# A change to a kernel

A Trainium2 kernel in Tile for eight cores. Each change is traced through the code before it is run; then its result is given, and at the end why.

## The inputs

From the reference program:

~~~python
kernel_name = 'mk_sandwich_d1_jaxref_r8_7b3f67'
_drawn_inputs = setup_float32
def setup_float32(seed: int=0):
    np.random.seed(seed)
    _w = jnp.asarray
    def _L0_attn_setup():
        import jax, jax.numpy as jnp
        import numpy as np
        B, S, D, H, HD = (2, 256, 128, 16, 64)
        key = jax.random.key(0)
        ks = jax.random.split(key, 5)
        sc = 1.0 / np.sqrt(D)
        return {'x': jax.random.normal(ks[0], (B, S, D), jnp.float32), 'Wq': jax.random.normal(ks[1], (D, H, HD), jnp.float32) * sc, 'bq': jnp.zeros((H, HD), jnp.float32), 'Wk': jax.random.normal(ks[2], (D, H, HD), jnp.float32) * sc, 'bk': jnp.zeros((H, HD), jnp.float32), 'Wv': jax.random.normal(ks[3], (D, H, HD), jnp.float32) * sc, 'bv': jnp.zeros((H, HD), jnp.float32), 'Wo': jax.random.normal(ks[4], (H, HD, D), jnp.float32) * (1.0 / np.sqrt(H * HD)), 'bo': jnp.zeros((D,), jnp.float32)}
    _L0_attn_in = _L0_attn_setup()
    def _L0_ffn_setup():
        import jax, jax.numpy as jnp
        import numpy as np
        D_MODEL, D_FF, RANK = (128, 512, 32)
        B, S = (4, 512)
        key = jax.random.key(0)
        ks = jax.random.split(key, 7)
        return {'x': jax.random.normal(ks[0], (B, S, D_MODEL), dtype=jnp.float32), 'U1': jax.random.normal(ks[1], (D_MODEL, RANK), dtype=jnp.float32) * 0.02, 'V1': jax.random.normal(ks[2], (RANK, D_FF), dtype=jnp.float32) * 0.02, 'b1': jnp.zeros((D_FF,), dtype=jnp.float32), 'U2': jax.random.normal(ks[3], (D_FF, RANK), dtype=jnp.float32) * 0.02, 'V2': jax.random.normal(ks[4], (RANK, D_MODEL), dtype=jnp.float32) * 0.02, 'b2': jnp.zeros((D_MODEL,), dtype=jnp.float32)}
    _L0_ffn_in = _L0_ffn_setup()
    _d = {'L0_attn_x': _L0_attn_in['x'], 'L0_attn_Wq': _L0_attn_in['Wq'], 'L0_attn_bq': _L0_attn_in['bq'], 'L0_attn_Wk': _L0_attn_in['Wk'], 'L0_attn_bk': _L0_attn_in['bk'], 'L0_attn_Wv': _L0_attn_in['Wv'], 'L0_attn_bv': _L0_attn_in['bv'], 'L0_attn_Wo': _L0_attn_in['Wo'], 'L0_attn_bo': _L0_attn_in['bo'], 'L0_ffn_U1': _L0_ffn_in['U1'], 'L0_ffn_V1': _L0_ffn_in['V1'], 'L0_ffn_b1': _L0_ffn_in['b1'], 'L0_ffn_U2': _L0_ffn_in['U2'], 'L0_ffn_V2': _L0_ffn_in['V2'], 'L0_ffn_b2': _L0_ffn_in['b2']}
    _x0 = _d['L0_attn_x']
    _d['L0_attn_x'] = jax.random.normal(jax.random.fold_in(jax.random.key(0), 1), (2, 2048, 128), dtype=_x0.dtype)
    del _x0
    return _d
def setup_float32(seed=0):
    import zlib
    import numpy as np
    out = dict(_drawn_inputs(seed))
    spreads = {'L0_attn_bq': (0.0, 0.269),
     'L0_attn_bk': (0.0, 0.8),
     'L0_attn_bv': (0.0, 0.1),
     'L0_attn_bo': (0.0, 0.1),
     'L0_ffn_b1': (0.0, 0.408),
     'L0_ffn_b2': (0.0, 0.1)}
    factors = {'L0_ffn_U1': 8.0, 'L0_ffn_V1': 8.0, 'L0_ffn_U2': 3.36, 'L0_ffn_V2': 2.795}
    for name, (base, spread) in spreads.items():
        noise = np.random.default_rng([zlib.crc32(name.encode()), seed]).standard_normal(out[name].shape)
        drawn = base * np.exp(spread * noise) if base else spread * noise
        out[name] = jnp.asarray(drawn.astype(out[name].dtype))
    for name, factor in factors.items():
        out[name] = (out[name] * factor).astype(out[name].dtype)
    return out
def setup_inputs():
    return {k: jnp.asarray(v).astype(jnp.bfloat16) for k, v in setup_float32(0).items()}
~~~

## The kernel

This version passes the check below. Lines that stand in the diff are not repeated here, as marked.

~~~python
import concourse.bass as bass
import concourse.tile as tile
from concourse import mybir
from concourse.masks import make_identity
F32 = mybir.dt.float32
BF16 = mybir.dt.bfloat16
I32 = mybir.dt.int32
OP = mybir.AluOpType
AF = mybir.ActivationFunctionType
AX = mybir.AxisListType
EPS = 1e-5
NB, S, D, H, HD, FF = 2, 2048, 128, 16, 64, 512
# ... lines 13 to 19 stand in the diff
        "L0_attn_Wq": (None, heads, None),
        "L0_attn_Wk": (None, heads, None),
        "L0_attn_Wv": (None, heads, None),
        "L0_attn_bq": (heads, None),
        "L0_attn_bk": (heads, None),
        "L0_attn_bv": (heads, None),
    }
# ... lines 27 to 192 stand in the diff
        for n in range(4):
# ... lines 194 to 402 stand in the diff
~~~

## The check

Each version is built for the chip and then run in the instruction-level simulator with its race detector on. The run must end, and the outputs must be finite and agree with the reference within bounds. A version can fail by a data race, a semaphore race, a deadlock, NaN or inf, wrong values, a read of memory that it has not written, or a refusal by the build. The simulator fills memory that was never written with NaN and refuses most reads of bytes that still belong to an earlier tile. Tile gives a tile its slot at its first write; tiles of one tag take their slots in the order in which the code first writes them, while other ready work may be reordered; a deadlock over slots is found when the kernel is built. The race detector takes semaphore waits and drains, with what follows from them, as order. Queue order serves between TensorE's matmuls and transposes, except in the row-tile case below; on another engine it does not order a compute instruction's write after an earlier compute instruction's read, whatever the distance. It also counts as data races, when nothing orders them, two engines on one PSUM bank and 32-partition quadrant, reads included; two matmuls from different row tiles of one tiling mode into one bank and quadrant; and two Pool instructions in which different Q7 cores both read or both write the same 16 partitions, the cores being counted from each operand's start partition. A wait on an engine's compute instruction covers its earlier compute instructions. Most reads of SBUF or PSUM bytes last written under another tensor's name are refused, padding included.

## Change 1, to the kernel above

~~~diff
--- before.py
+++ after.py
@@ -13,7 +13,8 @@
 QB = 512
 NT = S // QB
 KT = S // 128
-MAGIC = 1597463007.0
+NCH = NB * NT
+NF = NCH // 2
 def input_shard_spec():
     heads = ("core_a", "core_b", "hbm")
     return {
@@ -27,166 +28,189 @@
 class Kernel:
     def __init__(self, tc, ins, out):
         self.tc, self.nc, self.ins, self.out = tc, tc.nc, ins, out
-    def norm_stats(self, srcs, n, parts, tag):
-        nc, sm = self.nc, self.small
-        v = nc.vector
-        st = sm.tile([128, n, 6], F32, name="st", tag="st" + tag)
-        for i, s in enumerate(srcs):
-            v.bn_stats(st[:parts, i, :], s)
-        return self.norm_from_stats(st, n, parts, tag)
-    def norm_from_stats(self, st, n, parts, tag):
-        nc, sm = self.nc, self.small
-        v = nc.vector
-        t = sm.tile([128, 8, n], F32, name="lnw", tag="lnw" + tag)
-        def c(i):
-            return t[:parts, i, :]
-        me, m2e, mo, m2o = (st[:parts, :, k] for k in (1, 2, 4, 5))
-        v.tensor_tensor(c(0), me, mo, OP.add)
-        v.tensor_tensor(c(1), me, mo, OP.subtract)
-        v.scalar_tensor_tensor(c(2), m2e, 128.0 * EPS, m2o, OP.add, OP.add)
-        v.scalar_tensor_tensor(c(3), c(1), 0.25, c(1), OP.mult, OP.mult)
-        v.scalar_tensor_tensor(c(4), c(2), 1.0 / 128.0, c(3), OP.mult, OP.add)
-        ve = c(4)
-        v.tensor_scalar(c(5).bitcast(I32), ve.bitcast(I32), 1, None, OP.arith_shift_right)
-        v.tensor_scalar(c(6).bitcast(I32), c(5).bitcast(I32), -1.0, MAGIC, OP.mult, OP.add)
-        y = c(6)
-        for k in range(2):
-            v.scalar_tensor_tensor(c(1), y, -0.5, y, OP.mult, OP.mult)
-            v.tensor_tensor(c(2), c(1), ve, OP.mult)
-            v.scalar_tensor_tensor(y, c(2), 1.5, y, OP.add, OP.mult)
-        v.scalar_tensor_tensor(c(7), c(0), -0.5, y, OP.mult, OP.mult)
-        return c(6), c(7)
     def build(self):
-        tc, nc = self.tc, self.nc
+        tc = self.tc
         with (
             tc.sbuf_pool(name="consts", bufs=1) as self.const,
             tc.sbuf_pool(name="acts", bufs=1) as self.acts,
             tc.sbuf_pool(name="work", bufs=2) as self.work,
-            tc.sbuf_pool(name="small", bufs=2) as self.small,
-            tc.sbuf_pool(name="pp", bufs=10) as self.pp,
-            tc.sbuf_pool(name="tree", bufs=3) as self.tree,
+            tc.sbuf_pool(name="small", bufs=3) as self.small,
+            tc.sbuf_pool(name="pp", bufs=18) as self.pp,
+            tc.sbuf_pool(name="tree", bufs=6) as self.tree,
             tc.psum_pool(name="ps_s", bufs=2) as self.ps_s,
             tc.psum_pool(name="ps_acc", bufs=1) as self.ps_acc,
             tc.psum_pool(name="ps_m", bufs=2) as self.ps_m,
         ):
-            self.load_consts()
-            self.attention()
-    def load_consts(self):
+            with tc.manual_schedule():
+                self.attention()
+    def load_x(self, eng, b, g):
+        t = self.const.tile([128, 4, D], BF16, name=f"xg{b}_{g}")
+        eng.dma_start(
+            out=t[:], in_=self.ins["L0_attn_x"][b, g * QB : (g + 1) * QB, :].rearrange("(p n) d -> p n d", n=4)
+        )
+        self.xg[b, g] = t
+    def load_first(self):
         nc, const, ins = self.nc, self.const, self.ins
-        x = ins["L0_attn_x"]
-        self.xg = {}
-        engs = [nc.sync, nc.scalar]
-        for g in range(NT):
-            t = const.tile([128, 4, D], BF16, name=f"xg0_{g}")
-            engs[g % 2].dma_start(out=t[:], in_=x[0, g * QB : (g + 1) * QB, :].rearrange("(p n) d -> p n d", n=4))
-            self.xg[0, g] = t
-            if g == 0:
-                self.w = {}
-                for i, nm in enumerate(("q", "k", "v")):
-                    wt = const.tile([128, 128], BF16, name=f"w{nm}")
-                    engs[(i + 1) % 2].dma_start(out=wt[:], in_=ins["L0_attn_W" + nm].rearrange("d h k -> d (h k)"))
-                    self.w[nm] = wt
-        self.bqk = {}
-        for nm in ("q", "k"):
+        self.xg, self.w, self.bqk = {}, {}, {}
+        def weight(eng, nm):
+            wt = const.tile([128, 128], BF16, name=f"w{nm}")
+            eng.dma_start(out=wt[:], in_=ins["L0_attn_W" + nm].rearrange("d h k -> d (h k)"))
+            self.w[nm] = wt
+        def bias(eng, nm):
             bt = const.tile([128, 1], BF16, name=f"b{nm}")
-            nc.gpsimd.dma_start(out=bt[:], in_=ins["L0_attn_b" + nm].rearrange("h (k o) -> (h k) o", o=1))
+            eng.dma_start(out=bt[:], in_=ins["L0_attn_b" + nm].rearrange("h (k o) -> (h k) o", o=1))
             self.bqk[nm] = bt
+        self.load_x(nc.sync, 0, 0)
+        weight(nc.scalar, "k")
+        weight(nc.scalar, "q")
+        bias(nc.sync, "k")
+        bias(nc.sync, "q")
+        self.load_x(nc.scalar, 0, 1)
         self.rows = const.tile([1, 128 + 128 + 128 + 512], BF16, name="rows")
         self.bv = self.rows[:, 0:128]
         self.bo = self.rows[:, 128:256]
         self.b2 = self.rows[:, 256:384]
         self.b1 = self.rows[:, 384:896]
-        nc.gpsimd.dma_start(out=self.bv, in_=ins["L0_attn_bv"].rearrange("(o h) k -> o (h k)", o=1))
-        nc.gpsimd.dma_start(out=self.bo, in_=ins["L0_attn_bo"].rearrange("(o k) -> o k", o=1))
-        nc.gpsimd.dma_start(out=self.b2, in_=ins["L0_ffn_b2"].rearrange("(o k) -> o k", o=1))
-        nc.gpsimd.dma_start(out=self.b1, in_=ins["L0_ffn_b1"].rearrange("(o k) -> o k", o=1))
+        weight(nc.scalar, "v")
+        nc.sync.dma_start(out=self.bv, in_=ins["L0_attn_bv"].rearrange("(o h) k -> o (h k)", o=1))
+        self.load_x(nc.sync, 0, 2)
+        self.load_x(nc.sync, 0, 3)
+        for g in range(NT):
+            self.load_x(nc.sync, 1, g)
+    def first_consts(self):
+        nc, const = self.nc, self.const
         self.ident = const.tile([128, 128], BF16, name="ident")
         make_identity(nc, self.ident[:])
+        self.nhalf = const.tile([128, 16], F32, name="nhalf")
+        nc.gpsimd.memset(self.nhalf[:], -0.5)
         self.ones = const.tile([1, 128], BF16, name="ones")
-        nc.vector.memset(self.ones[:], 1.0)
-        for g in range(NT):
-            t = const.tile([128, 4, D], BF16, name=f"xg1_{g}")
-            nc.sync.dma_start(out=t[:], in_=x[1, g * QB : (g + 1) * QB, :].rearrange("(p n) d -> p n d", n=4))
-            self.xg[1, g] = t
-        self.wo = const.tile([128, 8, D], BF16, name="wo")
-        nc.gpsimd.dma_start(out=self.wo[:], in_=ins["L0_attn_Wo"].rearrange("(r h) k m -> (h k) r m", h=2))
+        nc.gpsimd.memset(self.ones[:], 1.0)
+        self.onec = const.tile([128, 1], BF16, name="onec")
+        nc.gpsimd.memset(self.onec[:], 1.0)
+    def load_late(self):
+        nc, const, ins = self.nc, self.const, self.ins
+        q = nc.sync
+        self.wo0 = const.tile([128, 8, D], BF16, name="wo0")
+        q.dma_start(out=self.wo0[:], in_=ins["L0_attn_Wo"].rearrange("(r h) k m -> (h k) r m", h=2))
+        q.dma_start(out=self.bo, in_=ins["L0_attn_bo"].rearrange("(o k) -> o k", o=1))
+        q.dma_start(out=self.b2, in_=ins["L0_ffn_b2"].rearrange("(o k) -> o k", o=1))
+        q.dma_start(out=self.b1, in_=ins["L0_ffn_b1"].rearrange("(o k) -> o k", o=1))
         self.u1 = const.tile([128, 32], BF16, name="u1")
-        nc.gpsimd.dma_start(out=self.u1[:], in_=ins["L0_ffn_U1"][:, :])
+        q.dma_start(out=self.u1[:], in_=ins["L0_ffn_U1"][:, :])
         self.v1 = const.tile([32, FF], BF16, name="v1")
-        nc.gpsimd.dma_start(out=self.v1[:], in_=ins["L0_ffn_V1"][:, :])
+        q.dma_start(out=self.v1[:], in_=ins["L0_ffn_V1"][:, :])
         self.u2 = const.tile([128, 4, 32], BF16, name="u2")
-        nc.gpsimd.dma_start(out=self.u2[:], in_=ins["L0_ffn_U2"].rearrange("(f p) r -> p f r", p=128))
-        self.v2 = const.tile([32, D], BF16, name="v2")
-        nc.gpsimd.dma_start(out=self.v2[:], in_=ins["L0_ffn_V2"][:, :])
-        self.onehot = const.tile([128, 16, 16], BF16, name="onehot")
-        nc.gpsimd.memset(self.onehot[:], 0.0)
-        for i in range(16):
-            nc.gpsimd.memset(self.onehot[:, i, i : i + 1], 1.0)
-        self.pick = const.tile([16, 8, 2, 64], BF16, name="pick")
-        idv = self.ident[0:16, 0:16].rearrange("k (n h) -> k n h", h=2).unsqueeze(3).broadcast_to([16, 8, 2, 64])
-        nc.vector.tensor_copy(self.pick[:], idv)
-        pid = nc.gpsimd.partition_id()
-        xr = x.rearrange("b (t s p) d -> (b t) s p d", s=8, p=64)
-        self.rounds = [(0, 1), (2, 3), (4, 5), (6,), (7,)]
-        self.xo = const.tile([128, len(self.rounds), D], BF16, name="xo")
-        for r, chs in enumerate(self.rounds):
-            for cc, ch in enumerate(chs):
-                nc.gpsimd.dma_start(
-                    out=self.xo[cc * 64 : cc * 64 + 64, r, :],
-                    in_=xr[ch, bass.ds(pid, 1), :, :].rearrange("s p d -> (s p) d"),
-                )
+        q.dma_start(out=self.u2[:], in_=ins["L0_ffn_U2"].rearrange("(f p) r -> p f r", p=128))
+        self.v20 = const.tile([32, D], BF16, name="v20")
+        q.dma_start(out=self.v20[:], in_=ins["L0_ffn_V2"][:, :])
+        pid = q.partition_id()
+        xr = ins["L0_attn_x"].rearrange("b (t s p) d -> (b t) s p d", s=8, p=64)
+        self.xo = const.tile([128, NF, D], BF16, name="xo")
+        for ch in range(NCH):
+            f, cc = divmod(ch, 2)
+            q.dma_start(
+                out=self.xo[cc * 64 : cc * 64 + 64, f, :],
+                in_=xr[ch, bass.ds(pid, 1), :, :].rearrange("s p d -> (s p) d"),
+            )
+    def grab(self):
+        while self.held >= 2:
+            yield
+        self.held += 1
+    def drop(self):
+        self.held -= 1
     def mm_tile(self, shape, dtype, name):
         return self.ps_m.tile(shape, dtype, name=name, tag="m")
-    def prep_ffn_weights(self):
+    def centred(self, src, shape, name):
         nc, const = self.nc, self.const
+        dst = const.tile(shape, BF16, name=name)
+        n = shape[1] if len(shape) == 3 else 1
+        m = const.tile([shape[0], n, 1], F32, name=name + "m")
+        s3 = src if len(shape) == 3 else src.unsqueeze(1)
+        d3 = dst[:] if len(shape) == 3 else dst[:].unsqueeze(1)
+        nc.vector.tensor_reduce(out=m[:, :, 0], in_=s3, op=OP.add, axis=AX.X)
+        nc.vector.scalar_tensor_tensor(
+            d3, m[:].broadcast_to([shape[0], n, D]), -1.0 / D, s3, OP.mult, OP.add
+        )
+        return dst
+    def prep_weights(self):
+        nc, const = self.nc, self.const
+        self.wo = self.centred(self.wo0[:], [128, 8, D], "wo")
+        yield
+        self.v2 = self.centred(self.v20[:], [32, D], "v2")
+        self.bo_c = self.centred(self.bo, [1, D], "boc")
+        self.b2_c = self.centred(self.b2, [1, D], "b2c")
+        yield
+        yield from self.grab()
         ps = self.mm_tile([32, 5, 128], BF16, "pt")
         nc.tensor.transpose(ps[:, 0, :], self.u1[:], self.ident[:])
         for f in range(4):
             nc.tensor.transpose(ps[:, 1 + f, :], self.u2[:, f, :], self.ident[:])
         ut = const.tile([32, 5, 128], BF16, name="ut")
+        yield
         nc.vector.tensor_copy(ut[:], ps[:])
+        self.drop()
+        yield
+        yield
         self.w1 = const.tile([128, FF], BF16, name="w1")
+        yield from self.grab()
         ps = self.mm_tile([128, FF], F32, "pw1")
         nc.tensor.matmul(ps[:], lhsT=ut[:, 0, :], rhs=self.v1[:], start=True, stop=True)
+        yield
         nc.vector.tensor_copy(self.w1[:], ps[:])
+        self.drop()
+        yield from self.grab()
         self.w2 = const.tile([128, 4, D], BF16, name="w2")
         ps = self.mm_tile([128, 4, D], F32, "pw2")
         for f in range(4):
             nc.tensor.matmul(ps[:, f, :], lhsT=ut[:, 1 + f, :], rhs=self.v2[:], start=True, stop=True)
+        yield
         nc.vector.tensor_copy(self.w2[:], ps[:])
-    def alloc_batch(self, b):
-        a = self.acts
-        self.xnT = a.tile([128, S], BF16, name=f"xnT{b}")
-        self.qT = getattr(self, "qT", {})
-        self.kT = getattr(self, "kT", {})
-        self.vv = getattr(self, "vv", {})
-        self.xnTs = getattr(self, "xnTs", {})
-        self.xnTs[b] = self.xnT
-        for g in range(NT):
-            self.qT[b, g] = a.tile([128, QB], BF16, name=f"qT{b}_{g}")
-            self.kT[b, g] = a.tile([128, QB], BF16, name=f"kT{b}_{g}")
-            self.vv[b, g] = a.tile([128, 4, 128], BF16, name=f"v{b}_{g}")
-    def ln_groups(self, b, gs):
-        srcs = [self.xg[b, g][:, n, :] for g in gs for n in range(4)]
-        r, nb = self.norm_stats(srcs, len(srcs), 128, f"x{len(srcs)}")
-        for i, g in enumerate(gs):
-            xn = self.work.tile([128, 4, D], BF16, name="xn", tag="xn")
-            for n in range(4):
-                k = i * 4 + n
-                self.nc.gpsimd.tensor_scalar(
-                    xn[:, n, :], self.xg[b, g][:, n, :], r[:, k : k + 1], nb[:, k : k + 1], OP.mult, OP.add
-                )
-            ps = self.mm_tile([128, 4, 128], BF16, "pxT")
-            for n in range(4):
-                self.nc.tensor.transpose(ps[:, n, :], xn[:, n, :], self.ident[:])
-            dst = self.xnTs[b][:, g * QB : (g + 1) * QB].rearrange("d (p n) -> d n p", n=4)
-            self.nc.vector.tensor_copy(dst, ps[:])
+        self.drop()
+    def norm_stats(self, srcs, parts, tag):
+        nc, sm, v = self.nc, self.small, self.nc.vector
+        n = len(srcs)
+        st = sm.tile([128, n, 6], F32, name="st", tag="st" + tag)
+        mv = sm.tile([128, n, 2], F32, name="mv", tag="mv" + tag)
+        r = sm.tile([128, 2, n], F32, name="rs", tag="rs" + tag)
+        for i, s in enumerate(srcs):
+            v.bn_stats(st[:parts, i, :], s)
+        for i in range(n):
+            v.bn_aggr(mv[:parts, i, :], st[:parts, i, :])
+        v.tensor_scalar(r[:parts, 0, :], mv[:parts, :, 1], EPS, None, OP.add)
+        nc.gpsimd.tensor_tensor(r[:parts, 1, :], r[:parts, 0, :], self.nhalf[:parts, :n], OP.pow)
+        return mv[:parts, :, 0], r[:parts, 1, :]
+    def group_stats(self, b, g):
+        xg = self.xg[b, g]
+        self.st[b, g] = self.norm_stats([xg[:, n, :] for n in range(4)], 128, "x")
+    def group_norm(self, b, g, eng):
+        mean, r = self.st[b, g]
+        xn = self.work.tile([128, 4, D], BF16, name="xn", tag="xn", bufs=4)
+        for n in range(4):
+            eng.tensor_scalar(
+                xn[:, n, :], self.xg[b, g][:, n, :], mean[:, n : n + 1], r[:, n : n + 1], OP.subtract, OP.mult
+            )
+        self.xn[b, g] = xn
+    def group_T(self, b, g):
+        ps = self.mm_tile([128, 4, 128], BF16, "pxT")
+        for n in range(4):
+            self.nc.tensor.transpose(ps[:, n, :], self.xn[b, g][:, n, :], self.ident[:])
+        return ps
+    def group_T_evac(self, b, g, ps):
+        dst = self.xnT[b][:, g * QB : (g + 1) * QB].rearrange("d (p n) -> d n p", n=4)
+        self.nc.vector.tensor_copy(dst, ps[:])
     def proj_qk(self, b, g, nm):
-        nc = self.nc
+        ps = self.mm_tile([128, QB], F32, "pqk")
+        self.nc.tensor.matmul(
+            ps[:], lhsT=self.w[nm][:], rhs=self.xnT[b][:, g * QB : (g + 1) * QB], start=True, stop=True
+        )
+        return ps
+    def proj_qk_evac(self, b, g, nm, ps, on_act=False):
         dst = (self.qT if nm == "q" else self.kT)[b, g]
-        ps = self.mm_tile([128, QB], F32, "pqk")
-        nc.tensor.matmul(ps[:], lhsT=self.w[nm][:], rhs=self.xnTs[b][:, g * QB : (g + 1) * QB], start=True, stop=True)
-        nc.vector.tensor_scalar(dst[:], ps[:], self.bqk[nm][:], None, OP.add)
+        self.ready.add((nm, b, g))
+        if on_act:
+            self.nc.scalar.activation(dst[:], ps[:], AF.Identity, bias=self.bqk[nm][:], scale=1.0)
+        else:
+            self.nc.vector.tensor_scalar(dst[:], ps[:], self.bqk[nm][:], None, OP.add)
     def proj_v(self, b, g):
         nc = self.nc
         ps = self.mm_tile([128, 4, 128], F32, "pv")
@@ -194,209 +218,359 @@
             nc.tensor.matmul(ps[:, n, :], lhsT=self.ones[:], rhs=self.bv, start=True, stop=False)
             k = g * 4 + n
             nc.tensor.matmul(
-                ps[:, n, :], lhsT=self.xnTs[b][:, k * 128 : (k + 1) * 128], rhs=self.w["v"][:], start=False, stop=True
+                ps[:, n, :], lhsT=self.xnT[b][:, k * 128 : (k + 1) * 128], rhs=self.w["v"][:], start=False, stop=True
             )
-        nc.vector.tensor_copy(self.vv[b, g][:], ps[:])
-    def qk(self, ch, j):
+        return ps
+    def group(self, b, g, q_too=True):
+        if (b, g) not in self.st:
+            self.group_stats(b, g)
+            yield
+        if (b, g) not in self.xn:
+            self.group_norm(b, g, self.nc.gpsimd)
+            yield
+            yield
+        yield from self.grab()
+        ps = self.group_T(b, g)
+        self.group_T_evac(b, g, ps)
+        self.drop()
+        yield
+        yield from self.grab()
+        ps = self.proj_qk(b, g, "k")
+        self.proj_qk_evac(b, g, "k", ps)
+        self.drop()
+        yield from self.grab()
+        ps = self.proj_v(b, g)
+        yield
+        self.nc.vector.tensor_copy(self.vv[b, g][:], ps[:])
+        self.ready.add(("v", b, g))
+        self.drop()
+        yield
+        if q_too:
+            yield from self.group_q(b, g)
+    def group_q(self, b, g):
+        yield from self.grab()
+        ps = self.proj_qk(b, g, "q")
+        yield
+        self.proj_qk_evac(b, g, "q", ps)
+        self.drop()
+    def qk_mm(self, s, ch, j, h, m):
+        b, t = divmod(ch, NT)
+        k = self.kT[b, j // 4]
+        c0 = (j % 4) * 128 + 64 * m
+        hs = slice(64 * h, 64 * h + 64)
+        self.nc.tensor.matmul(
+            s[64 * m : 64 * m + 64, h, :],
+            lhsT=k[hs, c0 : c0 + 64],
+            rhs=self.qT[b, t][hs, :],
+            start=True,
+            stop=True,
+            tile_position=(64 * h, 64 * m),
+        )
+    def av_mm(self, acc, ch, j, p, h, m):
+        v = self.vv[ch // NT, j // 4]
+        ms = slice(64 * m, 64 * m + 64)
+        hs = slice(64 * h, 64 * h + 64)
+        self.nc.tensor.matmul(
+            acc[m][hs, :],
+            lhsT=v[ms, j % 4, hs],
+            rhs=p[ms, h, :],
+            start=(j == 0),
+            stop=(j == KT - 1),
+            tile_position=(64 * m, 64 * h),
+        )
+    def den_mm(self, den, leaves, t):
+        n = len(leaves)
+        for k in (2 * t, 2 * t + 1):
+            for i, lf in enumerate(leaves):
+                self.nc.tensor.matmul(
+                    den[:, k : k + 1],
+                    lhsT=lf[:, k % 2, t * 128 : t * 128 + 128],
+                    rhs=self.onec[:],
+                    start=i == 0,
+                    stop=i == n - 1,
+                )
+    def scale_rows(self, den):
         nc = self.nc
-        b, t = divmod(ch, NT)
-        s = self.ps_s.tile([128, 2, QB], F32, name="s", tag="s")
-        k = self.kT[b, j // 4]
-        c0 = (j % 4) * 128
-        for m in range(2):
-            for h in range(2):
-                hs = slice(64 * h, 64 * h + 64)
-                nc.tensor.matmul(
-                    s[64 * m : 64 * m + 64, h, :],
-                    lhsT=k[hs, c0 + 64 * m : c0 + 64 * m + 64],
-                    rhs=self.qT[b, t][hs, :],
-                    start=True,
-                    stop=True,
-                    tile_position=(64 * h, 64 * m),
-                )
-        return s
-    def av(self, ch, j, p, acc):
+        rd = self.small.tile([128, 8], BF16, name="rd", tag="rd")
+        with nc.allow_low_precision("softmax denominators feed a bf16 product"):
+            nc.vector.reciprocal(rd[:], den[:])
+        rx = self.small.tile([128, 8, 64], BF16, name="rx", tag="rx")
+        nc.vector.tensor_copy(rx[:], rd[:].unsqueeze(2).broadcast_to([128, 8, 64]))
+        return rx
+    def spread(self, rd):
+        rb = self.mm_tile([128, 4, 128], F32, "rb")
+        for t in range(4):
+            self.nc.tensor.matmul(
+                rb[:, t, :],
+                lhsT=rd[:, 2 * t : 2 * t + 2, :].rearrange("p h c -> p (h c)"),
+                rhs=self.ident[:],
+                start=True,
+                stop=True,
+            )
+        return rb
+    def finish(self, ch, acc):
         nc = self.nc
-        b = ch // NT
-        v = self.vv[b, j // 4]
-        for h in range(2):
-            for m in range(2):
-                ms = slice(64 * m, 64 * m + 64)
-                hs = slice(64 * h, 64 * h + 64)
-                nc.tensor.matmul(
-                    acc[m][hs, :],
-                    lhsT=v[ms, j % 4, hs],
-                    rhs=p[ms, h, :],
-                    start=(j == 0),
-                    stop=(j == KT - 1),
-                    tile_position=(64 * m, 64 * h),
-                )
-    def finish_chunk(self, ch, acc, leaves):
+        a0 = self.work.tile([128, QB], F32, name="a0", tag="a0")
+        nc.vector.tensor_copy(a0[:], acc[0][:])
+        o = self.work.tile([128, QB], F32, name="o", tag="o")
+        nc.vector.tensor_tensor(o[:], acc[1][:], a0[:], OP.add)
+        yield
+        while len(self.leaves[ch]) < 4 or self.u < self.leaf_at[ch] + 4:
+            yield
+        yield from self.grab()
+        den = self.mm_tile([128, 8], F32, "den")
+        for t in range(4):
+            self.den_mm(den, self.leaves[ch], t)
+            if t % 2:
+                yield
+        rd = self.scale_rows(den)
+        self.drop()
+        yield
+        yield from self.grab()
+        rb = self.spread(rd)
+        yield
+        ot = self.work.tile([128, 8, 64], BF16, name="ot", tag="ot")
+        nc.vector.tensor_tensor(
+            ot[:].rearrange("p s c -> p (s c)"), rb[:].rearrange("p t c -> p (t c)"), o[:], OP.mult
+        )
+        self.drop()
+        yield
+        self.exchange(ch, ot)
+        if ch % 2 == 1:
+            for _ in range(4):
+                yield
+            yield from self.ffn(ch // 2)
+    def exchange(self, ch, ot):
+        f, cc = divmod(ch, 2)
+        sem = self.cc.sems[ch]
+        self.cc.remote_dma_broadcast_einops(
+            self.recv[f][:, :, cc * 64 : cc * 64 + 64], ot[:], remote_sem=sem, rearrange="R q S c -> S q R c"
+        )
+        self.cc.wait_inc(sem, 16, acquire=[self.recv[f][:, :, cc * 64 : cc * 64 + 64]])
+    def ffn(self, f, tail=False):
         nc = self.nc
-        v = nc.vector
-        a0 = self.work.tile([128, QB], F32, name="a0", tag="a0")
-        v.tensor_copy(a0[:], acc[0][:])
-        o = self.work.tile([128, QB], F32, name="o", tag="o")
-        v.tensor_tensor(o[:], acc[1][:], a0[:], OP.add)
-        den = self.mm_tile([16, 64], F32, "den")
-        n_mm = 16 * len(leaves)
-        i = 0
-        for q in range(8):
-            for h in range(2):
-                for lf in leaves:
-                    nc.tensor.matmul(
-                        den[:],
-                        lhsT=self.onehot[:, 2 * q + h, :],
-                        rhs=lf[:, h, q * 64 : q * 64 + 64],
-                        start=(i == 0),
-                        stop=(i == n_mm - 1),
-                    )
-                    i += 1
-        rd = self.small.tile([16, 64], BF16, name="rd", tag="rd")
-        with nc.allow_low_precision("softmax denominators feed a bf16 product"):
-            v.reciprocal(rd[:], den[:])
-        rb = self.mm_tile([128, 8, 64], F32, "rb")
-        for q in range(8):
-            nc.tensor.matmul(rb[:, q, :], lhsT=self.pick[:, q, :, :].rearrange("k h d -> k (h d)"), rhs=rd[:], start=True, stop=True)
-        r, cc = next((r, chs.index(ch)) for r, chs in enumerate(self.rounds) if ch in chs)
-        if cc == 0:
-            n = 64 * len(self.rounds[r])
-            self.ot[r] = self.work.tile([128, 8, n], BF16, name=f"ot{n}", tag=f"ot{n}")
-        v.tensor_tensor(
-            self.ot[r][:, :, cc * 64 : cc * 64 + 64], rb[:], o[:].rearrange("p (s c) -> p s c", s=8), OP.mult
-        )
-        return r, cc == len(self.rounds[r]) - 1
-    def exchange(self, r):
-        tc, nc = self.tc, self.nc
-        n = 64 * len(self.rounds[r])
-        recv = self.work.tile([128, 8, n], BF16, name=f"recv{r}", tag=f"recv{r}", bufs=1)
-        with tc.collective(replica_groups=[list(range(8))], shared_outs=[recv[:]], sems=1) as cc:
-            inc = cc.remote_dma_broadcast_einops(
-                recv[:], self.ot[r][:], remote_sem=cc.sems[0], rearrange="R q S c -> S q R c"
-            )
-            cc.wait_inc(cc.sems[0], 16, acquire=[recv[:]])
-        return recv
-    def ffn(self, r, recv):
-        nc = self.nc
-        v = nc.vector
-        n = 64 * len(self.rounds[r])
+        v, g = nc.vector, nc.gpsimd
+        n = 128
+        recv = self.recv[f]
+        yield from self.grab()
         y = self.mm_tile([n, D], F32, "y")
-        nc.tensor.matmul(y[:], lhsT=self.ones[:, :n], rhs=self.bo, start=True, stop=False)
+        nc.tensor.matmul(y[:], lhsT=self.ones[:, :n], rhs=self.bo_c[:], start=True, stop=False)
         for c in range(8):
             nc.tensor.matmul(y[:], lhsT=recv[:, c, :], rhs=self.wo[:, c, :], start=False, stop=(c == 7))
-        rs, nb = self.norm_stats([y[:]], 1, n, "f")
+        yield
+        _, rs = self.norm_stats([y[:]], n, "f")
+        yield
         x1 = self.work.tile([128, D], F32, name="x1", tag="x1")
-        v.tensor_scalar(x1[:n, :], y[:], rs, nb, OP.mult, OP.add)
-        v.tensor_tensor(x1[:n, :], x1[:n, :], self.xo[:n, r, :], OP.add)
-        rs, nb = self.norm_stats([x1[:n, :]], 1, n, "f")
+        v.scalar_tensor_tensor(x1[:], y[:], rs, self.xo[:, f, :], OP.mult, OP.add)
+        self.drop()
+        mean, rs = self.norm_stats([x1[:]], n, "f")
+        yield
         xn = self.work.tile([128, D], BF16, name="xn2", tag="xn2")
-        v.tensor_scalar(xn[:n, :], x1[:n, :], rs, nb, OP.mult, OP.add)
+        v.tensor_scalar(xn[:], x1[:], mean, rs, OP.subtract, OP.mult)
+        yield
+        yield from self.grab()
         pt = self.mm_tile([128, n], BF16, "pt2")
-        nc.tensor.transpose(pt[:], xn[:n, :], self.ident[:n, :n])
-        xnT = self.work.tile([128, n], BF16, name="xn2T", tag=f"xn2T{n}")
+        nc.tensor.transpose(pt[:], xn[:], self.ident[:])
+        xnT = self.work.tile([128, n], BF16, name="xn2T", tag="xn2T")
+        yield
         v.tensor_copy(xnT[:], pt[:])
+        self.drop()
+        yield
+        yield from self.grab()
         u = self.mm_tile([128, 4, n], F32, "u")
-        for f in range(4):
-            fs = slice(f * 128, f * 128 + 128)
-            nc.tensor.matmul(u[:, f, :], lhsT=self.b1[:, fs], rhs=self.ones[:, :n], start=True, stop=False)
-            nc.tensor.matmul(u[:, f, :], lhsT=self.w1[:, fs], rhs=xnT[:], start=False, stop=True)
-        uh = self.work.tile([128, 4, n], F32, name="uh", tag=f"uh{n}")
-        v.tensor_scalar(uh[:], u[:], 0.5, None, OP.mult)
-        z = self.work.tile([128, 4, n], F32, name="z", tag=f"z{n}")
-        g = nc.gpsimd
-        g.tensor_tensor(z[:], uh[:], uh[:], OP.mult)
-        c = 0.7978845608028654
-        g.tensor_scalar(z[:], z[:], 8 * 0.044715 * c, 2 * c, OP.mult, OP.add)
-        g.tensor_tensor(z[:], z[:], uh[:], OP.mult)
-        nc.scalar.activation(z[:], z[:], AF.Tanh)
-        gl = self.work.tile([128, 4, n], BF16, name="gl", tag=f"gl{n}")
-        v.scalar_tensor_tensor(gl[:], z[:], 1.0, uh[:], OP.add, OP.mult)
+        for k in range(4):
+            fs = slice(k * 128, k * 128 + 128)
+            nc.tensor.matmul(u[:, k, :], lhsT=self.b1[:, fs], rhs=self.ones[:, :n], start=True, stop=False)
+            nc.tensor.matmul(u[:, k, :], lhsT=self.w1[:, fs], rhs=xnT[:], start=False, stop=True)
+        yield
+        gl = self.work.tile([128, 4, n], BF16, name="gl", tag="gl")
+        if tail:
+            nc.scalar.activation(gl[:], u[:], AF.Gelu_apprx_tanh)
+            self.drop()
+        else:
+            uh = self.work.tile([128, 4, n], F32, name="uh", tag="uh")
+            v.tensor_scalar(uh[:], u[:], 0.5, None, OP.mult)
+            self.drop()
+            yield
+            z = self.work.tile([128, 4, n], F32, name="z", tag="z")
+            g.tensor_tensor(z[:], uh[:], uh[:], OP.mult)
+            c = 0.7978845608028654
+            g.tensor_scalar(z[:], z[:], 8 * 0.044715 * c, 2 * c, OP.mult, OP.add)
+            g.tensor_tensor(z[:], z[:], uh[:], OP.mult)
+            for _ in range(7):
+                yield
+            nc.scalar.activation(z[:], z[:], AF.Tanh)
+            yield
+            yield
+            v.scalar_tensor_tensor(gl[:], z[:], 1.0, uh[:], OP.add, OP.mult)
+            yield
+            yield
+        yield from self.grab()
         fp = self.mm_tile([n, D], F32, "fp")
-        nc.tensor.matmul(fp[:], lhsT=self.ones[:, :n], rhs=self.b2, start=True, stop=False)
-        for f in range(4):
-            nc.tensor.matmul(fp[:], lhsT=gl[:, f, :], rhs=self.w2[:, f, :], start=False, stop=(f == 3))
-        rs, nb = self.norm_stats([fp[:]], 1, n, "f")
-        x2 = self.work.tile([128, D], F32, name="x2", tag="x2")
-        v.tensor_scalar(x2[:n, :], fp[:], rs, nb, OP.mult, OP.add)
+        nc.tensor.matmul(fp[:], lhsT=self.ones[:, :n], rhs=self.b2_c[:], start=True, stop=False)
+        for k in range(4):
+            nc.tensor.matmul(fp[:], lhsT=gl[:, k, :], rhs=self.w2[:, k, :], start=False, stop=(k == 3))
+        yield
+        _, rs = self.norm_stats([fp[:]], n, "f")
+        yield
         fin = self.work.tile([128, D], BF16, name="fin", tag="fin")
-        v.tensor_tensor(fin[:n, :], x2[:n, :], x1[:n, :], OP.add)
-        return fin
-    def gather(self, r, fin):
-        tc, nc = self.tc, self.nc
-        chs = self.rounds[r]
-        n = 64 * len(chs)
-        every = self.work.tile([128, 8, D], BF16, name=f"ev{r}", tag=f"ev{r}", bufs=1)
-        with tc.collective(replica_groups=[list(range(8))], shared_outs=[every[:n]], sems=1) as cc:
-            cc.remote_dma_broadcast_einops(every[:n], fin[:n, :], remote_sem=cc.sems[0], repeat="R p f -> S p R f")
-            cc.wait_inc(cc.sems[0], 16, acquire=[every[:n]])
-        for i, ch in enumerate(chs):
-            b, t = divmod(ch, NT)
-            nc.sync.dma_start(
+        v.scalar_tensor_tensor(fin[:], fp[:], rs, x1[:], OP.mult, OP.add)
+        self.drop()
+        yield
+        sem = self.cc.sems[NCH + f]
+        self.cc.remote_dma_broadcast_einops(self.every[f][:], fin[:], remote_sem=sem, repeat="R p f -> S p R f")
+        self.cc.wait_inc(sem, 16, acquire=[self.every[f][:]])
+        for _ in range(0 if tail else 4):
+            yield
+        for i, eng in enumerate((nc.sync, nc.scalar if tail else nc.sync)):
+            b, t = divmod(2 * f + i, NT)
+            eng.dma_start(
                 out=self.out[b, t * QB : (t + 1) * QB, :].rearrange("(s p) d -> p s d", s=8),
-                in_=every[i * 64 : i * 64 + 64],
+                in_=self.every[f][i * 64 : i * 64 + 64],
             )
     def attention(self):
+        nc, tc, a = self.nc, self.tc, self.acts
+        self.st, self.xn, self.xnT, self.qT, self.kT, self.vv = {}, {}, {}, {}, {}, {}
+        for b in range(NB):
+            self.xnT[b] = a.tile([128, S], BF16, name=f"xnT{b}")
+            for g in range(NT):
+                self.qT[b, g] = a.tile([128, QB], BF16, name=f"qT{b}_{g}")
+                self.kT[b, g] = a.tile([128, QB], BF16, name=f"kT{b}_{g}")
+                self.vv[b, g] = a.tile([128, 4, 128], BF16, name=f"v{b}_{g}")
+        self.recv = [a.tile([128, 8, 128], BF16, name=f"recv{f}") for f in range(NF)]
+        self.every = [a.tile([128, 8, D], BF16, name=f"every{f}") for f in range(NF)]
+        self.held = 0
+        self.ready = set()
+        self.load_first()
+        self.first_consts()
+        shared = [t[:] for t in self.recv + self.every]
+        with tc.collective(replica_groups=[list(range(8))], shared_outs=shared, sems=NCH + NF) as self.cc:
+            self.main_loop()
+    def main_loop(self):
         nc = self.nc
-        units = [(ch, j) for ch in range(NB * NT) for j in range(KT)]
-        self.ot = {}
-        self.alloc_batch(0)
-        self.alloc_batch(1)
-        bg = {}
-        def at(u, fn, *a):
-            bg.setdefault(u, []).append((fn, a))
-        self.ln_groups(0, [0])
-        self.proj_qk(0, 0, "k")
-        self.proj_qk(0, 0, "q")
-        self.proj_v(0, 0)
-        for g in range(1, 4):
-            at(max(0, 4 * g - 4), self.ln_groups, 0, [g])
-            at(4 * g - 3, self.proj_qk, 0, g, "k")
-            at(4 * g - 3, self.proj_v, 0, g)
-        for g in range(1, 4):
-            at(10 + g, self.proj_qk, 0, g, "q")
-        at(16, self.prep_ffn_weights)
-        at(20, self.ln_groups, 1, [0, 1, 2, 3])
-        for g in range(4):
-            at(24 + 3 * g, self.proj_qk, 1, g, "k")
-            at(25 + 3 * g, self.proj_v, 1, g)
-            at(26 + 3 * g, self.proj_qk, 1, g, "q")
+        units = [(ch, j) for ch in range(NCH) for j in range(KT)]
+        NU = len(units)
+        self.leaves = {ch: [] for ch in range(NCH)}
+        self.leaf_at = {}
+        self.late = []
+        self.group_stats(0, 0)
+        self.group_norm(0, 0, nc.vector)
+        ps = self.group_T(0, 0)
+        self.group_T_evac(0, 0, ps)
+        pk = self.proj_qk(0, 0, "k")
+        pq = self.proj_qk(0, 0, "q")
+        self.proj_qk_evac(0, 0, "k", pk)
+        self.proj_qk_evac(0, 0, "q", pq, on_act=True)
         ss = {}
         for u in range(2):
-            ss[u] = self.qk(*units[u])
-        acc = None
-        pend = {}
+            ss[u] = self.ps_s.tile([128, 2, QB], F32, name="s", tag="s")
+            for h in range(2):
+                for m in range(2):
+                    self.qk_mm(ss[u], *units[u], h, m)
+        pv = self.proj_v(0, 0)
+        nc.vector.tensor_copy(self.vv[0, 0][:], pv[:])
+        self.ready.add(("v", 0, 0))
+        self.group_stats(0, 1)
+        self.group_norm(0, 1, nc.gpsimd)
+        self.load_late()
+        tasks = []
+        starts = {}
+        def at(u, gen):
+            starts.setdefault(u, []).append(gen)
+        at(0, self.group(0, 1, False))
+        at(2, self.group(0, 2, False))
+        at(6, self.group(0, 3, False))
+        at(11, self.group_q(0, 1))
+        at(20, self.group_q(0, 2))
+        at(22, self.group_q(0, 3))
+        at(24, self.prep_weights())
+        for g in range(4):
+            at(34 + 6 * g, self.group(1, g))
+        l1q, l2q = [], []
+        nodes1 = {}
+        def tree_step():
+            if l1q and self.u >= 12:
+                ch, i, p0, p1 = l1q.pop(0)
+                t = self.tree.tile([128, 2, QB], BF16, name="t1", tag="t1")
+                nc.vector.tensor_tensor(t[:], p0[:], p1[:], OP.add)
+                if i % 2 == 0:
+                    nodes1[ch, i] = t
+                else:
+                    l2q.append((self.u + 2, ch, nodes1.pop((ch, i - 1)), t))
+            if l2q and l2q[0][0] <= self.u:
+                _, ch, t0, t1 = l2q.pop(0)
+                t = self.tree.tile([128, 2, QB], BF16, name="t2", tag="t2")
+                nc.gpsimd.tensor_tensor(t[:], t0[:], t1[:], OP.add)
+                self.leaves[ch].append(t)
+                self.leaf_at[ch] = self.u
+        acc, prev = None, None
         for u, (ch, j) in enumerate(units):
-            for fn, a in bg.get(u, []):
-                fn(*a)
-            for fn, a in pend.pop(u, []):
-                fn(*a)
+            self.u = u
+            tasks += starts.pop(u, [])
+            self.step(tasks)
+            need = [("v", ch // NT, j // 4)]
+            if u + 2 < NU:
+                c2, j2 = units[u + 2]
+                need += [("k", c2 // NT, j2 // 4), ("q", c2 // NT, c2 % NT)]
+            while not self.ready.issuperset(need):
+                self.late.append((u, [x for x in need if x not in self.ready]))
+                self.step(tasks)
             if j == 0:
                 acc = [self.ps_acc.tile([128, QB], F32, name=f"acc{m}") for m in range(2)]
-                leaves = []
             p = self.pp.tile([128, 2, QB], BF16, name="p", tag="p")
             nc.scalar.activation(p[:], ss.pop(u)[:], AF.Exp, scale=0.125)
-            if u + 2 < len(units):
-                ss[u + 2] = self.qk(*units[u + 2])
-            self.av(ch, j, p, acc)
-            level, node = 1, p
-            stack = leaves
-            while stack and stack[-1][0] == level and level < 4:
-                other = stack.pop()[1]
-                t = self.tree.tile([128, 2, QB], BF16, name=f"t{level}", tag=f"t{level}")
-                eng = nc.gpsimd if level == 2 else nc.vector
-                eng.tensor_tensor(t[:], other[:], node[:], OP.add)
-                node, level = t, level + 1
-            stack.append((level, node))
-            if j == KT - 1:
-                r, done = self.finish_chunk(ch, acc, [nd for _, nd in leaves])
-                if done:
-                    def post(r=r):
-                        recv = self.exchange(r)
-                        fin = self.ffn(r, recv)
-                        self.gather(r, fin)
-                    if u == len(units) - 1:
-                        post()
-                    else:
-                        pend.setdefault(u + 2, []).append((post, ()))
+            nxt = None
+            if u + 2 < NU:
+                nxt = ss[u + 2] = self.ps_s.tile([128, 2, QB], F32, name="s", tag="s")
+                for h in range(2):
+                    for m in range(2):
+                        self.qk_mm(nxt, *units[u + 2], h, m)
+            for h in range(2):
+                for m in range(2):
+                    self.av_mm(acc, ch, j, p, h, m)
+            if ch == NCH - 1 and j >= 14:
+                self.leaves[ch].append(p)
+            elif j % 2 == 1:
+                l1q.append((ch, j // 2, prev, p))
+            prev = p
+            tree_step()
+            if j == KT - 1 and ch < NCH - 1:
+                tasks.append(self.finish(ch, acc))
+        while l1q or l2q or nodes1:
+            self.u += 1
+            tree_step()
+            if not l1q and not l2q:
+                for k in sorted(nodes1):
+                    self.leaves[k[0]].append(nodes1[k])
+                nodes1.clear()
+        while tasks:
+            self.step(tasks)
+        self.tail(acc)
+    def step(self, tasks):
+        for gen in list(tasks):
+            try:
+                next(gen)
+            except StopIteration:
+                tasks.remove(gen)
+    def tail(self, acc):
+        nc = self.nc
+        ch = NCH - 1
+        den = self.mm_tile([128, 8], F32, "den")
+        for t in range(4):
+            self.den_mm(den, self.leaves[ch], t)
+        a0 = self.work.tile([128, QB], F32, name="a0", tag="a0")
+        nc.scalar.activation(a0[:], acc[0][:], AF.Copy)
+        o = self.work.tile([128, QB], F32, name="o", tag="o")
+        nc.vector.tensor_tensor(o[:], acc[1][:], a0[:], OP.add)
+        nc.scalar.preload_act_table(AF.Gelu_apprx_tanh)
+        rd = self.scale_rows(den)
+        rb = self.spread(rd)
+        ot = self.work.tile([128, 8, 64], BF16, name="ot", tag="ot")
+        nc.vector.tensor_tensor(
+            ot[:].rearrange("p s c -> p (s c)"), rb[:].rearrange("p t c -> p (t c)"), o[:], OP.mult
+        )
+        self.exchange(ch, ot)
+        for _ in self.ffn(ch // 2, tail=True):
+            pass
 def kernel(tc, ins, outs):
     Kernel(tc, ins, outs[0]).build()
~~~

### Trace

1. Hunks in order.
   - Constants: `MAGIC` goes; `NCH` = 8 and `NF` = 4 arrive.
   - Pools: `pp` 18, `tree` 6, `small` 3; all work sits under `tc.manual_schedule()`.
   - Loads move to the sync and scalar queues. New consts include `nhalf`, `onec`, `wo0` and `v20`.
   - `grab`/`drop` count the holders of PSUM tag "m".
   - `centred` subtracts row means from Wo, V2, bo and b2.
   - `norm_stats` uses `bn_aggr` and a Pool `pow`.
   - `group`, `finish` and `ffn` become generators. `qk_mm`/`av_mm` loop h outer, m inner.
   - Denominators become 8 columns `[128, 8]`, spread through `rx` and `ident`.
   - One collective holds 12 semaphores, 4 `recv` and 4 `every` tiles. `tail` ends chunk 7.

2. PSUM space. `ps_s` has 2 slots of [128,2,512] F32, 4 KiB or two banks each: 4 banks. `acc0` and `acc1` take 2 and tag "m" takes 2. The sum is 8, exactly full.

3. Do row tiles collide? `qk_mm` writes `s[64 * m : 64 * m + 64, h, :]` at `tile_position=(64 * h, 64 * m)`: bank h only ever sees row tile 64h. `av_mm` writes `acc[m][hs, :]` at `(64 * m, 64 * h)`: bank m sees only row tile 64m. No bank mixes row tiles, and the swapped loop order changes nothing here. The two starts in one acc bank lie in different quadrants, and the Trainium skill's PSUM page says zero regions are per bank and quadrant.

4. Can tag "m" run out of slots? Each generator calls `grab` immediately before its tile's first write, calls `drop` after the last reader is emitted, and never grabs while holding. With `while self.held >= 2: yield`, at most one other holder exists at a new tile's first write, so one slot's readers are already issued. Before the loop: pxT is read, then pk and pq are written and both evacuated, then pv is written and evacuated before tasks begin. In `tail`, `while tasks` has emptied the holders. No slot cycle follows.

5. `ss` and `acc`. At unit u, Exp of `ss.pop(u)` is emitted before the tile for u+2 is written, so two slots suffice. `finish` is appended at the end of u=16c+15; its first step at u=16c+16 emits both reads of acc before that unit's `av_mm`. The single slot is free in time.

6. Does `tree` (6 slots per tag) or `pp` (18) starve? The gate `self.u >= 12` queues pairs 0..5 by u=11. At u=12, p0..p12 are live, 13 of 18; one pair leaves per unit while one arrives every second unit. For t1: tiles at u=12, 13, 14 and 15, with the first L2 at u=15, so about four are live. For t2, chunk 0: pairs 6 and 7 pop at 18 and 19, leaf four comes at 21, and `finish(0)` may take den at 25. Chunk 1 pairs pop at 20, 21, 22, 23, 25 and 27, giving leaves at 23, 25 and 29. The seventh live t2 would be at u=29; den matmuls are emitted at 25 and 26. `group_q(0,3)` started at 22 and ends by 23, and `prep_weights` grabs only at 26, so den is not blocked.
   Steady state: leaf four at 16c+17, den from 16c+21, next leaves at 16c+21, +25 and +29; den has eight units. The groups at 34, 40, 46 and 52 and an ffn hold slots for only a few steps each.

7. Do the `ready` loops end? `while not self.ready.issuperset(need)` needs the generator already started. k(0,1) starts at 0 and is ready at 1, needed at u=2. k(0,2): start 2, ready about 6, needed at 6. k(0,3): start 6, ready about 10, needed at 10. q(0,1): start 11, needed at 14. q(0,2): start 20, needed at 30. k and q(1,0): start 34, needed at 62. Every needed task is started; a late one merely gets extra steps.

8. Denominator algebra. `den[:, k : k + 1]` with k=2t+h sums leaf columns over 128 key partitions for queries t*128..+127, head h. All leaves for one column run before the next column's start, so a later start clears bits but not finished data. `rx` repeats each value 64 times; `spread` yields rb[(h c), q] = rd[q, 2t+h], matching o's (h d) rows. Column s*64+c of ot is query s*64+c. For chunk 7: pairs 0..5 give three t2, pair 6 remains in `nodes1` and is appended, and p14 and p15 are leaves directly: 12+2+2 = 16 tiles.

9. LN change. `centred` computes -sum/128 + src. y = recv·wo + bo_c then has zero mean up to bf16 rounding, so `y*rs + xo` equals the old form. w2 = U2·V2 with V2 centred, plus b2_c, serves fp likewise. x1 still subtracts its mean. `bn_aggr` output 1 is variance; EPS is added, and Pool raises it to -0.5 on SBUF operands starting at partition 0. The base is positive, so no NaN. Whether Pool takes `pow` the Trainium skill does not say.

10. New names and writers. `wo0`, `v20`, `rows`, `u1`, `v1` and `u2` are DMA-written before prep at u=24; the first ffn follows `finish(1)`, after u=37, when w1 and w2 have been emitted. `ident`, `onec`, `nhalf` and `ones` are set in `first_consts`. `xo` halves cc*64 get all 8 chunks. The bias DMAs carry no cast, and HWDGE may carry them.

11. Exchange. Each of 8 chunk sems and 4 gather sems is used once, with `wait_inc(sem, 16, ...)`; `recv[f]` halves are disjoint and no shared tile is reused, so neither a late peer write nor a shared increment can be confused. The y matmuls follow both acquires. Cores issue the same sequence, so their waits do not cross. `every` rows i*64 match chunk 2f+i.

12. Engines in `tail`: ACT Copy reads acc0, DVE reads acc1 and SBUF a0, so one PSUM input. Gelu reads u from PSUM after its matmuls and replaces the same tanh formula. ACT Identity takes the bf16 `bqk` pointer as bias; the ScalarE page allows per-partition pointers. Gelu arguments are moderate.

13. SBUF: pp 36 KiB, tree 24, acts 48, consts about 25, work about 30; far below the limit.

14. Weighing. The riskiest access is the seventh t2 write at u=29 against den's reads; `self.u < self.leaf_at[ch] + 4` lets those reads out at 25. No fault is established. What remains is builder acceptance of Pool `pow`, the bf16 ACT bias and one wide collective. The forecast is a pass.

Verdict before the run: it passes the check (chance of passing: 80 in 100).

### Result

The version passed the check.

## Why change 1 passed

A near version deadlocked:

~~~text
concourse.bass_interp.DeadlockException: Deadlock detected!
Tile pxT_1429 (needed by I-1430, InstMatmult from kernel.py::184) is waiting for a slot of tag 'm' of pool 'ps_m' (bufs=2); all of that tag's slots are held by den_1363, u_1412.
If the tiles on a line above must be live at the same time, raise bufs= for their tag or give some of them another tag.
Core 0, ins I-1431, InstMatmult from kernel.py::184 deadlocked waiting for instruction I-1430, InstMatmult from kernel.py::184 to start in instruction I-1431
Core 0, ins I-1432, InstMatmult from kernel.py::184 deadlocked waiting for instruction I-1430, InstMatmult from kernel.py::184 to start in instruction I-1432
[cut]
~~~

From that version to this one (the hunks that bear on the fault; 14 others are left out):

~~~diff
--- before.py
+++ after.py
@@ -113,4 +113,10 @@
                 in_=xr[ch, bass.ds(pid, 1), :, :].rearrange("s p d -> (s p) d"),
             )
+    def grab(self):
+        while self.held >= 2:
+            yield
+        self.held += 1
+    def drop(self):
+        self.held -= 1
     def mm_tile(self, shape, dtype, name):
         return self.ps_m.tile(shape, dtype, name=name, tag="m")
@@ -217,19 +230,28 @@
             yield
             yield
+        yield from self.grab()
         ps = self.group_T(b, g)
         self.group_T_evac(b, g, ps)
-        yield
+        self.drop()
+        yield
+        yield from self.grab()
         ps = self.proj_qk(b, g, "k")
         self.proj_qk_evac(b, g, "k", ps)
+        self.drop()
+        yield from self.grab()
         ps = self.proj_v(b, g)
         yield
         self.nc.vector.tensor_copy(self.vv[b, g][:], ps[:])
+        self.ready.add(("v", b, g))
+        self.drop()
         yield
         if q_too:
             yield from self.group_q(b, g)
     def group_q(self, b, g):
+        yield from self.grab()
         ps = self.proj_qk(b, g, "q")
         yield
         self.proj_qk_evac(b, g, "q", ps)
+        self.drop()
     def qk_mm(self, s, ch, j, h, m):
         b, t = divmod(ch, NT)
@@ -296,11 +318,14 @@
         while len(self.leaves[ch]) < 4 or self.u < self.leaf_at[ch] + 4:
             yield
+        yield from self.grab()
         den = self.mm_tile([128, 8], F32, "den")
         for t in range(4):
             self.den_mm(den, self.leaves[ch], t)
-            yield
+            if t % 2:
+                yield
         rd = self.scale_rows(den)
-        yield
-        yield
+        self.drop()
+        yield
+        yield from self.grab()
         rb = self.spread(rd)
         yield
@@ -346,5 +375,7 @@
         yield
         v.tensor_copy(xnT[:], pt[:])
-        yield
+        self.drop()
+        yield
+        yield from self.grab()
         u = self.mm_tile([128, 4, n], F32, "u")
         for k in range(4):
@@ -356,7 +387,9 @@
         if tail:
             nc.scalar.activation(gl[:], u[:], AF.Gelu_apprx_tanh)
+            self.drop()
         else:
             uh = self.work.tile([128, 4, n], F32, name="uh", tag="uh")
             v.tensor_scalar(uh[:], u[:], 0.5, None, OP.mult)
+            self.drop()
             yield
             z = self.work.tile([128, 4, n], F32, name="z", tag="z")
@@ -405,4 +440,6 @@
         self.recv = [a.tile([128, 8, 128], BF16, name=f"recv{f}") for f in range(NF)]
         self.every = [a.tile([128, 8, D], BF16, name=f"every{f}") for f in range(NF)]
+        self.held = 0
+        self.ready = set()
         self.load_first()
         self.first_consts()
@@ -468,9 +508,12 @@
             self.u = u
             tasks += starts.pop(u, [])
-            for gen in list(tasks):
-                try:
-                    next(gen)
-                except StopIteration:
-                    tasks.remove(gen)
+            self.step(tasks)
+            need = [("v", ch // NT, j // 4)]
+            if u + 2 < NU:
+                c2, j2 = units[u + 2]
+                need += [("k", c2 // NT, j2 // 4), ("q", c2 // NT, c2 % NT)]
+            while not self.ready.issuperset(need):
+                self.late.append((u, [x for x in need if x not in self.ready]))
+                self.step(tasks)
             if j == 0:
                 acc = [self.ps_acc.tile([128, QB], F32, name=f"acc{m}") for m in range(2)]
~~~

The easiest place to break is PSUM tag 'm', which has two slots shared by interleaved generators. What keeps it right is `while self.held >= 2:` in `grab`. A generator may start a tile only while at most one other generator is between its first write and its last emitted reader, so one slot can always be freed by instructions already emitted.

The near version lacked that count. Its `finish` yielded after each of four `den_mm` calls before `scale_rows(den)`. Its `ffn` yielded between writing `u` and the `uh` read. Its `group` wrote `pxT` whenever its turn came. The message shows that meeting: `pxT_1429` waits, with both slots held by `den_1363` and `u_1412`. Likely the transposes of `group(1, 3)` came between two `den_mm` calls of chunk 2, before `scale_rows`. The remaining work that frees the slots then stood later in the emitted order, behind the transposes.

The deciding rule comes from the message and from the stated Tile behaviour, a slot is taken at first write, in code order, together with `tc.manual_schedule()`, which keeps each engine's instructions in the order written, so that readers emitted later cannot go first. In the new version `drop` follows each tile's last reader, and no generator grabs while holding. Because `grab` can delay a task, `while not self.ready.issuperset(need)` keeps stepping tasks until the k, q and v writes that a unit needs are emitted.

The trace in hindsight. The forecast was right. Step 4 decided it: it names the count, the drop after the last reader, and the fact that no generator grabs while holding, which is exactly what the near version lacked. Step 14 ranks the seventh `t2` write at u=29 as riskiest; its recount holds, but the failure seen next door was on tag 'm'. Steps 9 and 14 left open whether Pool takes `pow`, the bf16 bias on ScalarE and the single wide collective; the pass settles that the build and simulator accept them, not the chip. Step 9 also takes the layout of `bn_aggr` output from its use rather than from a printed definition.

To carry over. When generators that share a small PSUM tag are interleaved, count at each tile's first write how many other tiles of that tag still have readers to be emitted. Also check that any delay added to bound that count cannot move a producer past its consumer.
